# Sliding-window attention layer with a top-two mixture of experts

A Trainium2 kernel in raw Bass, and a series of changes to it. Each change is traced through the code, then its result is given.

The kernel runs an attention layer over `B` = 4 batches in `NU` units of eight query blocks, normalises the result, and scatters each token's row for up to two of `E` = 8 experts through the DRAM tensor `dispatched`. Each expert reads its `CAP` = 320 rows back, applies its three weight matrices on the tensor engine in high and low parts, and scatters the weighted rows to `returned`, from which the final loop adds, normalises and stores each batch. The five engine programs are written by hand in one block: sync loads, GpSimd splits weights and issues the scatters, scalar and vector evacuate PSUM, and scalar issues the output stores. Buffers rotate over two, three or four slots, and only semaphore counts order one engine against another. The expert rows `ye` and the stored rows `zo` use two slots each, with one semaphore per parity for the DMAs that read them.

## The inputs

The reference program's inputs, by name, type and shape:

~~~text
L0_attn_x: float32 [4, 512, 128]
L0_attn_Wq: float32 [128, 128]
L0_attn_bq: float32 [128]
L0_attn_Wk: float32 [128, 128]
L0_attn_bk: float32 [128]
L0_attn_Wv: float32 [128, 128]
L0_attn_bv: float32 [128]
L0_attn_Wo: float32 [128, 128]
L0_attn_bo: float32 [128]
L0_ffn_Wg: float32 [128, 8]
L0_ffn_bg: float32 [8]
L0_ffn_W1: float32 [8, 128, 512]
L0_ffn_W2: float32 [8, 128, 512]
L0_ffn_W3: float32 [8, 512, 128]
~~~

## The kernel

This version passes the check below. Parts that the changes do not touch are left out, as marked.

~~~python
from contextlib import ExitStack
import numpy as np
import concourse.bass as bass
from concourse import mybir
ALU = mybir.AluOpType
ACT = mybir.ActivationFunctionType
AX = mybir.AxisListType.X
F32 = mybir.dt.float32
F32R = mybir.dt.float32r
FP16 = mybir.dt.float16
BF16 = mybir.dt.bfloat16
I32 = mybir.dt.int32
P = 128
B, S, D = 4, 512, 128
T = B * S
NT = T // P
NH, HD = 16, 8
HG, NG = 4, 4
HALF = 16
QB, KW = 32, 64
UB = 8
UT = UB * QB
NU = T // UT
PAIRS = [(0, 2), (1, 3), (4, 6), (5, 7)]
SP = S + 2 * HALF
NTERM = 3
KR = NTERM * HG * HD
OC = 2 * HG * HD + 2
E, H, CAP = 8, 512, 320
HC = H // P
ROW = D + 2
TR = S // P
ROUNDS = NU + 3
BIG = -1.0e30
SCALE = float(HD) ** -0.5
EPS = 1e-5
def constants():
    import ml_dtypes
    bf16 = ml_dtypes.bfloat16
    p = np.arange(P)
    c = {}
    c["c_ident"] = np.eye(P, dtype=np.float32)
    c["c_identb"] = np.eye(P).astype(bf16)
    j, k = np.arange(QB)[:, None, None], np.arange(KW)[None, None, :]
    b = np.arange(S // QB)[None, :, None]
    key = QB * b - HALF + k
    seen = (k >= j) & (k <= j + 2 * HALF) & (key >= 0) & (key < S)
    mask = np.where(seen, 0.0, BIG)
    c["c_mask"] = mask.astype(bf16)
    c["c_onehot"] = (p[None, :] % QB == np.arange(QB)[:, None]).astype(bf16)
    aux = np.zeros((96, 2, 4, NG, P), np.float32)
    for half in range(2):
        for i, pair in enumerate(PAIRS):
            for g in range(NG):
                for s, blk in enumerate(pair):
                    cols = slice(KW * s, KW * s + KW)
                    aux[blk * NG + g, half, i, g, cols] = 1
                    aux[32 + blk * NG + g, half, i, g, cols] = 1
                    aux[64:96, half, i, g, cols] = mask[:, half * UB + blk, :]
    c["c_aux"] = aux.reshape(96, -1).astype(bf16)
    c["c_tri"] = (p[:, None] <= p[None, :]).astype(bf16)
    c["c_merge"] = (p[:, None] % QB == np.arange(QB)[None, :]).astype(np.float16)
    vx = np.zeros((P, 4 * NG, OC), np.float16)
    vx[:KW, :, 64] = 1
    vx[KW:, :, 65] = 1
    c["c_vx"] = vx.reshape(P, -1)
    f = np.zeros((P, 64), np.float32)
    f[:, 0:4] = p[:, None] // QB == np.arange(HG)
    f[:, 4:8] = (p[:, None] % 32) // HD == np.arange(HG)
    f[:, 8:16] = E - np.arange(E)
    f[:, 16:32] = T * 0 + p[:, None] + P * np.arange(NT)
    c["c_small"] = f
    d = np.zeros((E * CAP, ROW), np.float32)
    d[:, D + 1] = 2 * T + np.arange(E * CAP)
    c["c_disp"] = d
    return c
def layer_kernel(nc, x, Wq, bq, Wk, bk, Wv, bv, Wo, bo, Wg, bg, W1, W2, W3,
                 c_ident, c_identb, c_mask, c_onehot, c_aux, c_tri, c_merge, c_vx, c_small, c_disp, out):
    x_d = x.rearrange("b (t p) d -> b p t d", p=P)
    out_d = out.rearrange("b (t p) d -> b p t d", p=P)
    disp = nc.dram_tensor("dispatched", [E * CAP + 2 * T, ROW], F32).ap()
    back = nc.dram_tensor("returned", [2 * T + E * CAP, D], F32).ap()
    order = []
    for u in range(ROUNDS):
        if u < NU:
            if u % 2 == 0:
                order += [("xT", u // 2), ("q", u // 2), ("k", u // 2)]
            order += [("V", u)]
        for j in range(4):
            order += [use for use in after_step(u, j) if use[0] in PSUM_USES]
        if u < NU:
            order += [("mT", u)]
    spare = {use: n for n, use in enumerate(order)}
    with ExitStack() as ctx:
        def sem(name):
            return ctx.enter_context(nc.semaphore(name))
        def sb(name, shape, dt, c=ctx):
            return c.enter_context(nc.sbuf_tensor(name, shape, dt))
        def ps(name, dt=F32):
            return ctx.enter_context(nc.psum_tensor(name, [P, 512], dt))
        w_hi = sb("w_hi", [P, E, 3 * H], F32R)
        w_lo = sb("w_lo", [P, E, 3 * H], F32R)
        w_raw = sb("w_raw", [P, 3, H], F32)
        x2a = sb("x2a", [P, NT, ROW], F32)
# ... lines 105 to 121 left out
        k3 = sb("k3", [KR, 2, NG, SP], FP16, actx)
        qx = sb("qx", [KR, 2, NG, UB, HG * QB], FP16, actx)
        vx_hi = sb("vx_hi", [P, 2, 4 * NG, OC], FP16, actx)
        vx_lo = sb("vx_lo", [P, 2, 4 * NG, OC], FP16, actx)
# ... lines 126 to 140 left out
        identb = sb("identb", [P, P], BF16, actx)
        mask = sb("mask", [QB, S // QB, KW], BF16, actx)
        onehot = sb("onehot", [QB, P], BF16, actx)
        aux = sb("aux", [96, 2, 4, NG, P], BF16, actx)
        tri = sb("tri", [P, P], BF16, actx)
        ones = sb("ones", [P, P], BF16, actx)
        merge = sb("merge", [P, QB], FP16, actx)
        bias = sb("bias", [P, 4], F32, actx)
        bo_row = sb("bo_row", [P, D], F32, actx)
# ... lines 150 to 176 left out
        yT = sb("yT", [P, 2, CAP], F32, ectx)
        ye = sb("ye", [P, 2, 3, D], F32, ectx)
        ret = sb("ret", [P, 3, 3], I32, ectx)
        y01 = sb("y01", [P, 2, 2, TR, D], F32, ectx)
        z = sb("z", [P, 2, TR, D], F32, ectx)
        zo = sb("zo", [P, 2, TR, D], F32, ectx)
        ectx.close()
        s_bank = [ps("s_bank0"), ps("s_bank1")]
# ... lines 185 to 187 left out
        def mb(use):
            return m_bank[spare[use] % 2]
        def count(*use):
            return spare[use] + 1
        x_in = [sem(f"x_in{b}") for b in range(B)]
        wp_in, consts_in, tables_in, wg_in, mT_rows_in = map(sem, ("wp_in", "consts_in", "tables_in", "wg_in", "mT_rows_in"))
        zeroed, dram_set = sem("zeroed"), sem("dram_set")
        wp_split_hi, wp_split = sem("wp_split_hi"), sem("wp_split")
        spare_filled, spare_free = sem("spare_filled"), sem("spare_free")
        xT_hi_done = sem("xT_hi_done")
        qk_hi_done = sem("qk_hi_done")
        q3_in, k3_in = sem("q3_in"), sem("k3_in")
        qx_done = sem("qx_done")
        vx_hi_done = sem("vx_hi_done")
        s_filled, s_maxed = sem("s_filled"), sem("s_maxed")
        nmax_hi, nmax_split = sem("nmax_hi"), sem("nmax_split")
        t_filled, p32_done, p_hi_done, p_lo_done = map(sem, ("t_filled", "p32_done", "p_hi_done", "p_lo_done"))
        o_filled, o32_done, o_hi_done, o_lo_done = map(sem, ("o_filled", "o32_done", "o_hi_done", "o_lo_done"))
        at_hi_done = sem("at_hi_done")
        bo_added = sem("bo_added")
        var_done, rstd_done, x2_done, x2b_done = map(sem, ("var_done", "rstd_done", "x2_done", "x2b_done"))
        gap_done, egap_done, label_done = map(sem, ("gap_done", "egap_done", "label_done"))
        rows_done, sent = sem("rows_done"), [sem(f"sent{i}") for i in range(2)]
        w_in = [sem(f"w_in{i}") for i in range(3)]
        w_hi_done, w_split = sem("w_hi_done"), sem("w_split")
        xe_in = [sem(f"xe_in{i}") for i in range(3)]
        xeT_filled, xeT_hi_done, xeT_split = map(sem, ("xeT_filled", "xeT_hi_done", "xeT_split"))
        ab_filled, gate_done, h_done, h_hi_done, h_split = map(sem, ("ab_filled", "gate_done", "h_done", "h_hi_done", "h_split"))
        w3_done, yT_done, yb_filled, ye_done, ret_done = map(sem, ("w3_done", "yT_done", "yb_filled", "ye_done", "ret_done"))
        returned = [sem("returned_even"), sem("returned_odd")]
        y_in = [sem("y_in0"), sem("y_in1")]
        fin_var, fin_rstd, fin_done = sem("fin_var"), sem("fin_rstd"), sem("fin_done")
        stored = [sem("stored_even"), sem("stored_odd")]
        chain = sem("vector_chain")
        block = ctx.enter_context(nc.Block())
        @block.sync
        def _(sp):
            sp.dma_start(x_sb[:, 0:TR, :], x_d[0]).then_inc(x_in[0], 16)
            for i, w in enumerate((Wq, Wk, Wv, Wo)):
                sp.dma_start(p32[:, 0, i * D:(i + 1) * D], w).then_inc(wp_in, 16)
            for t, src in ((ident[:], c_ident), (small[:], c_small), (identb[:], c_identb),
                           (vx_hi[:, 0].rearrange("p a c -> p (a c)"), c_vx),
                           (vx_hi[:, 1].rearrange("p a c -> p (a c)"), c_vx),
                           (mask[:], c_mask), (onehot[:], c_onehot),
                           (merge[:], c_merge), (tri[:], c_tri),
                           (bias[:, 0:1], bq.rearrange("(a b) -> a b", b=1)),
                           (bias[:, 1:2], bk.rearrange("(a b) -> a b", b=1)),
                           (bias[:, 2:3], bv.rearrange("(a b) -> a b", b=1))):
                sp.dma_start(t, src).then_inc(consts_in, 16)
            for i in range(2):
                sp.dma_start(mT[64:96, i, :], c_onehot).then_inc(mT_rows_in, 16)
            sp.dma_start(aux[:].rearrange("p a b c d -> p (a b c d)"), c_aux).then_inc(tables_in, 16)
            sp.dma_start(wg[:], Wg).then_inc(tables_in, 16)
            sp.dma_start(bo_row[:], bo.partition_broadcast(P)).then_inc(tables_in, 16)
            sp.dma_start(bg_row[:], bg.partition_broadcast(P)).then_inc(tables_in, 16)
            for b in range(1, B):
                sp.dma_start(x_sb[:, b * TR:(b + 1) * TR, :], x_d[b]).then_inc(x_in[b], 16)
            def w_load(n):
                e, part = divmod(n, 3)
                if n >= 3:
                    sp.wait_ge(w_split, n - 2)
                dst, src = w_raw[:, n % 3, :], (W1, W2, W3)[part][e]
                if part == 2:
                    dst, src = dst.rearrange("p (c d) -> p c d", c=HC), src.rearrange("(c p) d -> p c d", p=P)
                sp.dma_start(dst, src).then_inc(w_in[part], 16)
            for u in range(NU):
                if u % 2 == 0:
                    b = u // 2
                    for i, dst in enumerate((q3, k3)):
                        sp.wait_ge(spare_free, count("qk"[i], b))
                        if i == 0 and b >= 1:
                            sp.wait_ge(qx_done, HG * 2 * b)
                        if i == 1 and b >= 2:
                            sp.wait_ge(s_filled, 8 * (b - 1))
                            sp.wait_ge(t_filled, 8 * (b - 1))
                        for g in range(NG):
                            rows = slice(32 * g, 32 * g + 32)
                            for term in range(NTERM):
                                part = qk_lo if term == 1 + i else qk_hi
                                to = (q3[32 * term:32 * term + 32, g, :] if i == 0 else
                                      k3[32 * term:32 * term + 32, b % 2, g, HALF:HALF + S])
                                sp.dma_start(to, part[rows, i, :]).then_inc((q3_in, k3_in)[i], 16)
                if u == 0:
                    sp.dma_start(disp[0:E * CAP, :], c_disp).then_inc(dram_set, 16)
                    sp.wait_ge(zeroed, 1)
                    for i in range(2 * T * D // (P * 1024)):
                        rows = 1024 * P // D
                        sp.dma_start(back[i * rows:(i + 1) * rows, :].rearrange("(p r) d -> p (r d)", p=P),
                                     zero[:]).then_inc(dram_set, 16)
                for i in range(3):
                    w_load(3 * u + i)
            for e in range(E):
                if e == 0:
                    for i in range(2):
                        sp.wait_ge(sent[i], 16 * TR * 2 * 2)
                if e >= 3:
                    sp.wait_ge(ye_done, 3 * (e - 2))
                    sp.wait_ge(ret_done, 2 * (e - 2))
                rows = disp[e * CAP:(e + 1) * CAP, :]
                sp.dma_start(xe[:, e % 3, 0:2, :], rows[0:256, :].rearrange("(j p) d -> p j d", p=P)).then_inc(xe_in[e % 3], 16)
                sp.dma_start(xe[0:64, e % 3, 2, :], rows[256:CAP, :]).then_inc(xe_in[e % 3], 16)
            for i in range(2):
                sp.wait_ge(returned[i], 48 * E // 2)
            for b in range(B):
                if b >= 2:
                    sp.wait_ge(fin_done, TR * (b - 1))
                for i in range(2):
                    src = back[i * T + b * S:i * T + (b + 1) * S, :].rearrange("(t p) d -> p t d", p=P)
                    sp.dma_start(y01[:, b % 2, i], src).then_inc(y_in[b % 2], 16)
            for i in range(2):
                sp.wait_ge(stored[i], 16 * B // 2)
        @block.gpsimd
        def _(gp):
            gp.memset(zero[:], 0.0).then_inc(zeroed, 1)
            gp.memset(mhalf[:], -0.5).then_inc(zeroed, 1)
            gp.memset(ones[:], 1.0).then_inc(zeroed, 1)
            gp.memset(base[:], 0.0).then_inc(zeroed, 1)
            for t in (xT_hi, xT_lo):
                for i in range(2):
                    gp.memset(t[:, i, 0:HALF], 0.0).then_inc(zeroed, 1)
                    gp.memset(t[:, i, HALF + S:SP], 0.0).then_inc(zeroed, 1)
            for i in range(2):
                gp.memset(k3[:, i, :, 0:HALF], 0.0).then_inc(zeroed, 1)
                gp.memset(k3[:, i, :, HALF + S:SP], 0.0).then_inc(zeroed, 1)
            gp.memset(vx_lo[:], 0.0).then_inc(zeroed, 1)
            def w_split_third(n):
                e, part = divmod(n, 3)
                gp.wait_ge(w_in[part], 16 * (e + 1))
                cols = slice(part * H, (part + 1) * H)
                gp.tensor_copy(w_hi[:, e, cols], w_raw[:, n % 3, :]).then_inc(w_hi_done, 1)
                gp.wait_ge(w_hi_done, n + 1)
                gp.tensor_tensor(w_lo[:, e, cols], w_raw[:, n % 3, :], w_hi[:, e, cols].bitcast(F32),
                                 ALU.subtract).then_inc(w_split, 1)
            def o_low(n):
                j = n % 4
                gp.wait_ge(o_hi_done, n + 1)
                gp.tensor_tensor(o_lo[:, j].rearrange("p s (g c) -> p s g c", g=NG),
                                 o32[:, n % 2, :].rearrange("p (g s c) -> p s g c", g=NG, s=2),
                                 o_hi[:, j].rearrange("p s (g c) -> p s g c", g=NG),
                                 ALU.subtract).then_inc(o_lo_done, 1)
            for u in range(ROUNDS):
                if u < NU:
# ... lines 330 to 335 left out
                    for h in range(HG):
                        gp.tensor_scalar(qx[:, u % 2, :, :, h * QB:(h + 1) * QB], src, small[0:KR, 4 + h:5 + h],
                                         1.0, ALU.mult, ALU.mult).then_inc(qx_done, 1)
                if u == 0:
# ... lines 340 to 345 left out
                for j in range(4):
                    if 1 <= u <= NU and j < 3:
                        w_split_third(3 * (u - 1) + j)
                    if 1 <= u <= NU and j >= 1:
                        o_low(4 * (u - 1) + j - 1)
                    for what, i in after_step(u, j):
                        if what == "WO":
                            gp.wait_ge(var_done, i + 1)
                            gp.tensor_tensor(rstd[:, 0:2], vareps[:, 0:2], mhalf[:, 0:2], ALU.pow).then_inc(rstd_done, 1)
                        if what == "RK":
                            if i == 0:
                                gp.wait_ge(dram_set, 16 * 5)
                            gp.wait_ge(rows_done, i + 1)
                            for t in range(TR):
                                for k in range(2):
                                    rows = x2a[:, i * TR + t, :] if k == 0 else x2b[:, t, :]
                                    gp.indirect_dma_start(
                                        disp, bass.IndirectOffsetOnAxis(ap=index[:, k, t:t + 1], axis=0),
                                        rows, None).then_inc(sent[i % 2], 16)
                if 1 <= u <= NU:
                    o_low(4 * (u - 1) + 3)
            for e in range(E):
                gp.wait_ge(ye_done, 3 * (e + 1))
                gp.wait_ge(ret_done, 2 * (e + 1))
                for j in range(3):
                    n = P if j < 2 else 64
                    gp.indirect_dma_start(
                        back, bass.IndirectOffsetOnAxis(ap=ret[0:n, e % 3, j:j + 1], axis=0),
                        ye[0:n, e % 2, j, :], None).then_inc(returned[e % 2], 16)
            for b in range(B):
                gp.wait_ge(fin_var, b + 1)
                gp.tensor_tensor(rstd[:], vareps[:], mhalf[:], ALU.pow).then_inc(fin_rstd, 1)
        @block.scalar
        def _(act):
            def o_high(n):
                act.wait_ge(o32_done, n + 1)
                if n % 4 == 0 and n >= 4:
                    act.wait_ge(spare_filled, count("AT", n // 4 - 1))
                act.activation(o_hi[:, n % 4].rearrange("p s (g c) -> p s g c", g=NG),
                               o32[:, n % 2, :].rearrange("p (g s c) -> p s g c", g=NG, s=2), ACT.Copy).then_inc(o_hi_done, 1)
            act.wait_ge(wp_in, 64)
            act.activation(wp_hi[:].rearrange("p a b -> p (a b)"), p32[:, 0, :], ACT.Copy).then_inc(wp_split_hi, 1)
            act.wait_ge(consts_in, 16 * 12)
            act.wait_ge(zeroed, 17)
            for u in range(ROUNDS):
                if u < NU:
                    if u % 2 == 0:
                        b = u // 2
                        act.wait_ge(spare_filled, count("xT", b))
                        act.activation(xT_hi[:, b % 2, HALF:HALF + S], mb(("xT", b))[:, :], ACT.Copy).then_inc(xT_hi_done, 1)
                        for i, what in enumerate("qk"):
                            act.wait_ge(spare_filled, count(what, b))
                            if b >= 1:
                                act.wait_ge((q3_in, k3_in)[i], 16 * 12 * b)
# ... lines 400 to 432 left out
            def expert_in(e):
                act.wait_ge(xeT_filled, e + 1)
                act.activation(xeT_hi[:, e % 2, :], m_bank[0][:, 0:CAP], ACT.Copy).then_inc(xeT_hi_done, 1)
            def expert_out(e):
                act.wait_ge(w3_done, HC * (e + 1))
                if e >= 2:
                    act.wait_ge(yb_filled, e - 1)
                act.activation(yT[:, e % 2, :], o_bank[e % 2][:, 0:CAP], ACT.Copy).then_inc(yT_done, 1)
            expert_in(0)
            for m in range(HC * E + 4):
                if m < HC * E:
                    act.wait_ge(ab_filled, m + 1)
                    if m >= 2:
                        act.wait_ge(h_done, m - 1)
                    act.activation(gate[:, m % 2, :], s_bank[m % 2][:, 0:CAP], ACT.Silu).then_inc(gate_done, 1)
                if 1 <= m <= HC * E:
                    k = m - 1
                    act.wait_ge(h_done, k + 1)
                    if k >= 4:
                        act.wait_ge(w3_done, k - 3)
                    act.activation(h_hi[:, k % 4, :], h32[:, k % 2, :], ACT.Copy).then_inc(h_hi_done, 1)
                if m % HC == 3 and m // HC + 1 < E:
                    expert_in(m // HC + 1)
                if m % HC == 2 and m >= HC:
                    expert_out(m // HC - 1)
            for b in range(B):
                act.wait_ge(fin_done, TR * (b + 1))
                act.dma_start(out_d[b], zo[:, b % 2]).then_inc(stored[b % 2], 16)
        @block.vector
        def _(ve):
            steps = [0]
            def link(ins):
                steps[0] += 1
                ins.then_inc(chain, 1)
                ve.wait_ge(chain, steps[0])
            ve.wait_ge(wp_split_hi, 1)
            ve.tensor_tensor(wp_lo[:].rearrange("p a b -> p (a b)"), p32[:, 0, :],
                             wp_hi[:].rearrange("p a b -> p (a b)"), ALU.subtract).then_inc(wp_split, 1)
            ve.wait_ge(consts_in, 16 * 12)
            ve.wait_ge(zeroed, 17)
            def low_p(n):
                ve.wait_ge(p_hi_done, n + 1)
                if n >= 2:
                    ve.wait_ge(o_filled, n - 1)
                ve.tensor_tensor(p_lo[:, n % 2, :], p32[:, n % 2, :], p_hi[:, n % 2, :],
                                 ALU.subtract).then_inc(p_lo_done, 1)
            def normalise(n):
                ve.wait_ge(o_filled, n + 1)
                o = o_bank[n % 2][:, 0:NG * OC].rearrange("p (g c) -> p g c", g=NG)
                link(ve.reciprocal(rden[:], o[:, :, 64:66]))
                link(ve.tensor_tensor(rmask[:], rden[:].unsqueeze(3).to_broadcast([P, NG, 2, HG]),
                                      small[:, 0:4].unsqueeze(1).unsqueeze(1).to_broadcast([P, NG, 2, HG]), ALU.mult))
                if n >= 2:
                    ve.wait_ge(o_lo_done, n - 1)
                ve.tensor_tensor(o32[:, n % 2, :].rearrange("p (g a c) -> p g a c", g=NG, a=8),
                                 o[:, :, 0:64].rearrange("p g (a c) -> p g a c", a=8),
                                 rmask[:].rearrange("p g s h -> p g (s h)").unsqueeze(3).to_broadcast([P, NG, 8, HD]),
                                 ALU.mult).then_inc(o32_done, 1)
# ... lines 491 to 507 left out
            def place(b):
# ... lines 509 to 517 left out
                link(ve.tensor_tensor(flat[:], flat[:], slot[:], ALU.add))
                link(ve.tensor_scalar(valid[:], slot[:], float(CAP), None, ALU.is_le))
                tok = small[:, 16 + b * TR:16 + (b + 1) * TR]
                for k in range(2):
                    link(ve.tensor_scalar(slot[:, k, :], tok, float(E * CAP + k * T), None, ALU.add))
                link(ve.tensor_tensor(flat[:], flat[:], slot[:], ALU.subtract))
                link(ve.tensor_tensor(flat[:], flat[:], valid[:], ALU.mult))
# ... lines 525 to 527 left out
                ve.wait_ge(egap_done, b + 1)
                link(ve.tensor_scalar(wgt[:, 0, :], egap[:], 1.0, None, ALU.add))
                xa, xb = x2a[:, b * TR:(b + 1) * TR, D:ROW], x2b[:, :, D:ROW]
                link(ve.reciprocal(xa[:, :, 0], wgt[:, 0, :]))
                link(ve.tensor_tensor(xb[:, :, 0], xa[:, :, 0], egap[:], ALU.mult))
                link(ve.tensor_copy(xa[:, :, 1], tok))
                ve.wait_ge(x2b_done, b + 1)
                ve.tensor_scalar(xb[:, :, 1], tok, float(T), None, ALU.add).then_inc(rows_done, 1)
            for u in range(ROUNDS):
                if u < NU:
# ... lines 538 to 551 left out
                for j in range(4):
# ... lines 553 to 561 left out
                    for what, i in after_step(u, j):
# ... lines 563 to 566 left out
                        if what == "WO":
# ... lines 568 to 576 left out
                            for t in range(2):
                                link(ve.bn_aggr(mv[:, t, :], stats[:, t, :]))
                            ve.tensor_scalar(vareps[:, 0:2], mv[:, 0:2, 1], EPS, None, ALU.add).then_inc(var_done, 1)
                        if what == "XT2":
                            ve.wait_ge(spare_filled, count(what, i))
                            ve.tensor_copy(x2T[:], mb((what, i))[:, :]).then_inc(spare_free, 1)
                        if what == "LG":
                            route(i)
                        if what == "RK":
                            place(i)
                        if what == "norm":
                            ve.wait_ge(rstd_done, i + 1)
                            for t in range(2):
                                ve.tensor_scalar(x2a[:, 2 * i + t, 0:D], res[:, t, :], mv[:, t, 0:1], rstd[:, t:t + 1],
                                                 ALU.subtract, ALU.mult).then_inc(x2_done, 1)
                            ve.wait_ge(x2_done, 2 * i + 2)
                if u < NU:
                    ve.wait_ge(s_maxed, 4 * u + 4)
                    ve.tensor_copy(nmax2[:, 0, :], nmax[:, u % 2, :]).then_inc(nmax_hi, 1)
                    ve.wait_ge(nmax_hi, u + 1)
                    ve.tensor_tensor(nmax2[:, 1, :], nmax[:, u % 2, :], nmax2[:, 0, :], ALU.subtract).then_inc(nmax_split, 1)
                if 1 <= u <= NU:
                    normalise(4 * (u - 1) + 3)
                if u < NU:
                    ve.wait_ge(spare_filled, count("mT", u))
                    ve.tensor_copy(mT[0:64, u % 2, :], mb(("mT", u))[0:64, 0:64].bitcast(BF16)).then_inc(spare_free, 1)
            def expert_in(e):
                ve.wait_ge(xeT_hi_done, e + 1)
                ve.tensor_tensor(xeT_lo[:, e % 2, :], m_bank[0][:, 0:CAP], xeT_hi[:, e % 2, :].bitcast(F32),
                                 ALU.subtract).then_inc(xeT_split, 1)
                if e >= 3:
                    ve.wait_ge(returned[(e - 3) % 2], 48 * ((e - 3) // 2 + 1))
                ve.wait_ge(xe_in[e % 3], 32 * (e // 3 + 1))
                ve.tensor_copy(ret[:, e % 3, 0:2], xe[:, e % 3, 0:2, D + 1]).then_inc(ret_done, 1)
                ve.tensor_copy(ret[0:64, e % 3, 2:3], xe[0:64, e % 3, 2, D + 1:D + 2]).then_inc(ret_done, 1)
            def expert_back(e):
                ve.wait_ge(yb_filled, e + 1)
                if e >= 2:
                    ve.wait_ge(returned[e % 2], 48 * (e // 2))
                for j in range(3):
                    n = P if j < 2 else 64
                    ve.tensor_scalar(ye[0:n, e % 2, j, :], m_bank[1][0:n, j * D:(j + 1) * D], xe[0:n, e % 3, j, D:D + 1],
                                     None, ALU.mult).then_inc(ye_done, 1)
            expert_in(0)
            for m in range(HC * E + 5):
                if m < HC * E:
                    ve.wait_ge(gate_done, m + 1)
                    if m >= 2:
                        ve.wait_ge(h_hi_done, m - 1)
                        ve.wait_ge(h_split, m - 1)
                    ve.tensor_tensor(h32[:, m % 2, :], gate[:, m % 2, :], t_bank[m % 2][:, 0:CAP], ALU.mult).then_inc(h_done, 1)
                if 1 <= m <= HC * E:
                    k = m - 1
                    ve.wait_ge(h_hi_done, k + 1)
                    if k >= 4:
                        ve.wait_ge(w3_done, k - 3)
                    ve.tensor_tensor(h_lo[:, k % 4, :], h32[:, k % 2, :], h_hi[:, k % 4, :].bitcast(F32),
                                     ALU.subtract).then_inc(h_split, 1)
                if m % HC == 3 and m // HC + 1 < E:
                    expert_in(m // HC + 1)
                if m % HC == 0 and m >= 2 * HC:
                    expert_back(m // HC - 2)
            for b in range(B):
                ve.wait_ge(y_in[b % 2], 32 * (b // 2 + 1))
                link(ve.tensor_tensor(z[:, b % 2], y01[:, b % 2, 0], y01[:, b % 2, 1], ALU.add))
                link(ve.tensor_tensor(z[:, b % 2], z[:, b % 2], x2a[:, b * TR:(b + 1) * TR, 0:D], ALU.add))
                for t in range(TR):
                    link(ve.bn_stats(stats[:, t, :], z[:, b % 2, t, :]))
                for t in range(TR):
                    link(ve.bn_aggr(mv[:, t, :], stats[:, t, :]))
                ve.tensor_scalar(vareps[:], mv[:, :, 1], EPS, None, ALU.add).then_inc(fin_var, 1)
                ve.wait_ge(fin_rstd, b + 1)
                if b >= 2:
                    ve.wait_ge(stored[b % 2], 16 * (b // 2))
                for t in range(TR):
                    ve.tensor_scalar(zo[:, b % 2, t, :], z[:, b % 2, t, :], mv[:, t, 0:1], rstd[:, t:t + 1],
                                     ALU.subtract, ALU.mult).then_inc(fin_done, 1)
        @block.tensor
        def _(pe):
            def spare_bank(use):
                if spare[use] >= 2:
                    pe.wait_ge(spare_free, spare[use] - 1)
                return mb(use)
            def scores_q(n):
                u, j = divmod(n, 4)
                if n >= 2:
                    pe.wait_ge(s_maxed, n - 1)
                if j == 0:
                    pe.wait_ge(qx_done, HG * (u + 1))
                    pe.wait_ge(k3_in, 16 * 12 * (u // 2 + 1))
                bank, b, blk = s_bank[n % 2], u // 2, (u % 2) * UB + 2 * j
                pe.matmul(bank[:, :].rearrange("p (s g k) -> p s g k", s=2, g=NG), onehot[:],
                          mask[:, blk:blk + 2, :].unsqueeze(2).to_broadcast([QB, 2, NG, KW]),
                          start=True, stop=False, skip_group_check=True)
                for s in range(2):
                    for g in range(NG):
                        c = (s * NG + g) * KW
                        mm = pe.matmul(bank[:, c:c + KW], qx[:, u % 2, g, 2 * j + s, :],
                                       k3[:, b % 2, g, QB * (blk + s):QB * (blk + s) + KW],
                                       start=False, stop=True, skip_group_check=True)
                mm.then_inc(s_filled, 1)
            def scores_k(n):
# ... lines 679 to 685 left out
                for g in range(NG):
                    pe.matmul(bank[:, g * P:(g + 1) * P], aux[:, half, j, g, :], mT[:, u % 2, :],
                              start=(g == 0), stop=False, skip_group_check=True)
                for s, blk in enumerate(PAIRS[j]):
                    key = QB * (half * UB + blk)
                    for g in range(NG):
                        mm = pe.matmul(bank[KW * s:KW * s + KW, g * P:(g + 1) * P],
# ... lines 693 to 711 left out
            for u in range(ROUNDS):
                if u < NU:
# ... lines 714 to 730 left out
                    for i, (first, _) in enumerate(PAIRS):
                        key = QB * ((u % 2) * UB + first)
                        xh, xl = (t[:, b % 2, key:key + P] for t in (xT_hi, xT_lo))
                        o = m[:, i * D:(i + 1) * D]
# ... lines 735 to 738 left out
                for j in range(4):
# ... lines 740 to 748 left out
                    for what, i in after_step(u, j):
# ... lines 750 to 752 left out
                        if what == "AT":
                            pe.wait_ge(o_lo_done, 4 * i + 4)
                            for k, pair in enumerate(PAIRS):
                                for s, blk in enumerate(pair):
                                    o = m[:, blk * QB:(blk + 1) * QB]
                                    pe.matmul(o, o_hi[:, k, s, :], merge[:], start=True, stop=False)
                                    mm = pe.matmul(o, o_lo[:, k, s, :], merge[:], start=False, stop=True)
# ... lines 760 to 790 left out
            def expert_in(e):
                pe.wait_ge(xe_in[e % 3], 32 * (e // 3 + 1))
                if e == 0:
                    pe.wait_ge(spare_free, len(spare))
                if e >= 1:
                    pe.wait_ge(xeT_split, e)
                for j in range(3):
                    n = P if j < 2 else 64
                    mm = pe.transpose(m_bank[0][:, j * P:j * P + n], xe[0:n, e % 3, j, 0:D], ident[0:n, 0:n])
                mm.then_inc(xeT_filled, 1)
# ... lines 801 to 815 left out
            def down(m):
                e, c = divmod(m, HC)
                pe.wait_ge(h_split, m + 1)
                if c == 0 and e >= 2:
                    pe.wait_ge(yT_done, e - 1)
                cols = slice(2 * H + c * P, 2 * H + (c + 1) * P)
                o = o_bank[e % 2][:, 0:CAP]
                pe.matmul(o, w_hi[:, e, cols], h_hi[:, m % 4, :], start=(c == 0), stop=False)
                pe.matmul(o, w_hi[:, e, cols], h_lo[:, m % 4, :], start=False, stop=False)
                mm = pe.matmul(o, w_lo[:, e, cols], h_hi[:, m % 4, :], start=False, stop=(c == HC - 1))
                mm.then_inc(w3_done, 1)
            def expert_back(e):
                pe.wait_ge(yT_done, e + 1)
                if e >= 1:
                    pe.wait_ge(ye_done, 3 * e)
                for j in range(3):
                    n = P if j < 2 else 64
                    mm = pe.transpose(m_bank[1][0:n, j * D:(j + 1) * D], yT[:, e % 2, j * P:j * P + n], ident[:])
                mm.then_inc(yb_filled, 1)
# ... lines 835 to 844 left out
PSUM_USES = ("AT", "WO", "XT2", "LG", "RK")
def after_step(u, j):
# ... lines 847 to 858 left out
    if 0 <= unit < NU and unit % 2:
        if j == 0:
            uses.append(("LG", unit // 2))
        if j == 1:
            uses.append(("RK", unit // 2))
    return uses
_INS = ["L0_attn_x", "L0_attn_Wq", "L0_attn_bq", "L0_attn_Wk", "L0_attn_bk", "L0_attn_Wv", "L0_attn_bv",
        "L0_attn_Wo", "L0_attn_bo", "L0_ffn_Wg", "L0_ffn_bg", "L0_ffn_W1", "L0_ffn_W2", "L0_ffn_W3"]
def kernel(**inputs):
    import concourse.bacc as bacc
    from concourse.bass_utils import run_bass_kernel_spmd
    nc = bacc.Bacc("TRN2", target_bir_lowering=False, num_devices=1)
    arrays = {name: np.ascontiguousarray(inputs[name]) for name in _INS}
    arrays.update(constants())
    args = [nc.dram_tensor(name, a.shape, mybir.dt.from_np(a.dtype), kind="ExternalInput").ap()
            for name, a in arrays.items()]
    out = nc.dram_tensor("out", [B, S, D], F32, kind="ExternalOutput").ap()
    layer_kernel(nc, *args, out)
    results = run_bass_kernel_spmd(nc, [arrays], core_ids=[0])
    return results.results[0]["out"]
~~~

## The check

Each version is built for the chip and then run in the instruction-level simulator with its race detector on. The run must end, and the outputs must be finite and agree with the reference within bounds. A version can fail by a data race (a PSUM bank conflict among them), a semaphore race, a deadlock, NaN or inf, wrong values, a read of memory that it has not written, or a refusal by the build. The simulator fills memory that was never written with NaN and refuses most reads of bytes that still belong to an earlier tile.

## Change 1, to the kernel above

This one passes the check and is taken as given; a later change starts from it.

~~~diff
--- before.py
+++ after.py
@@ -46,8 +46,8 @@
     key = QB * b - HALF + k
     seen = (k >= j) & (k <= j + 2 * HALF) & (key >= 0) & (key < S)
     mask = np.where(seen, 0.0, BIG)
-    c["c_mask"] = mask.astype(bf16)
-    c["c_onehot"] = (p[None, :] % QB == np.arange(QB)[:, None]).astype(bf16)
+    c["c_mask"] = bf16(mask)
+    c["c_onehot"] = bf16(p[None, :] % QB == np.arange(QB)[:, None])
     aux = np.zeros((96, 2, 4, NG, P), np.float32)
     for half in range(2):
         for i, pair in enumerate(PAIRS):
~~~

## Change 2, on top of change 1

~~~diff
--- before.py
+++ after.py
@@ -35,12 +35,12 @@
 SCALE = float(HD) ** -0.5
 EPS = 1e-5
 def constants():
-    import ml_dtypes
-    bf16 = ml_dtypes.bfloat16
+    def bf16(a):
+        return (np.ascontiguousarray(a, dtype=np.float32).view(np.uint32) >> 16).astype(np.uint16)
     p = np.arange(P)
     c = {}
     c["c_ident"] = np.eye(P, dtype=np.float32)
-    c["c_identb"] = np.eye(P).astype(bf16)
+    c["c_identb"] = bf16(np.eye(P))
     j, k = np.arange(QB)[:, None, None], np.arange(KW)[None, None, :]
     b = np.arange(S // QB)[None, :, None]
     key = QB * b - HALF + k
@@ -57,8 +57,8 @@
                     aux[blk * NG + g, half, i, g, cols] = 1
                     aux[32 + blk * NG + g, half, i, g, cols] = 1
                     aux[64:96, half, i, g, cols] = mask[:, half * UB + blk, :]
-    c["c_aux"] = aux.reshape(96, -1).astype(bf16)
-    c["c_tri"] = (p[:, None] <= p[None, :]).astype(bf16)
+    c["c_aux"] = bf16(aux.reshape(96, -1))
+    c["c_tri"] = bf16(p[:, None] <= p[None, :])
     c["c_merge"] = (p[:, None] % QB == np.arange(QB)[None, :]).astype(np.float16)
     vx = np.zeros((P, 4 * NG, OC), np.float16)
     vx[:KW, :, 64] = 1
@@ -76,6 +76,7 @@
     return c
 def layer_kernel(nc, x, Wq, bq, Wk, bk, Wv, bv, Wo, bo, Wg, bg, W1, W2, W3,
                  c_ident, c_identb, c_mask, c_onehot, c_aux, c_tri, c_merge, c_vx, c_small, c_disp, out):
+    c_identb, c_mask, c_onehot, c_aux, c_tri = (a.bitcast(BF16) for a in (c_identb, c_mask, c_onehot, c_aux, c_tri))
     x_d = x.rearrange("b (t p) d -> b p t d", p=P)
     out_d = out.rearrange("b (t p) d -> b p t d", p=P)
     disp = nc.dram_tensor("dispatched", [E * CAP + 2 * T, ROW], F32).ap()
~~~

The change replaces `ml_dtypes.bfloat16` with a helper that keeps the upper 16 bits of each float32 as `uint16`, and bitcasts the five constants to BF16 inside `layer_kernel`. Two things are to be checked: whether truncation leaves the 0, 1 and `BIG` entries adequate for the masking, and whether `mybir.dt.from_np` and `bitcast(BF16)` carry `uint16` inputs into the BF16 tiles with bits and shapes intact.

The helper converts each array to float32, so a boolean becomes 0.0 or 1.0, then shifts its 32-bit words right by 16. 0.0 gives 0x0000 and 1.0 gives 0x3F80, which as BF16 are exactly 0 and 1. `BIG` is 0xF149F2CA and keeps 0xF149, about -9.95e29. `c_mask` and `c_aux` hold this same value as an additive term. Every query keeps an unmasked key, since `k` = `j + HALF` gives the key `QB * b + j`, inside 0 to 511. The truncated entries are adequate for the masking.

The five arrays made by `bf16` are `c_identb`, `c_mask`, `c_onehot`, `c_aux` and `c_tri`, and the new line rebinds these five in the same order on both sides. `from_np(a.dtype)` declares each as `uint16`, the type of the data supplied. `bitcast(BF16)` maps 2-byte elements to 2-byte elements, so counts, steps and offset stay. The Trainium skill's page "DMA: Bandwidth & Descriptors" lets only GpSimd DMAs cast. These sync DMAs see BF16 on both sides and copy bits unchanged.

Verdict: it passes the check.

Result: the version passed the check.

## Change 3, to the kernel above

~~~diff
--- before.py
+++ after.py
@@ -217,7 +217,7 @@
         returned = [sem("returned_even"), sem("returned_odd")]
         y_in = [sem("y_in0"), sem("y_in1")]
         fin_var, fin_rstd, fin_done = sem("fin_var"), sem("fin_rstd"), sem("fin_done")
-        stored = [sem("stored_even"), sem("stored_odd")]
+        stored = sem("stored")
         chain = sem("vector_chain")
         block = ctx.enter_context(nc.Block())
         @block.sync
@@ -294,8 +294,7 @@
                 for i in range(2):
                     src = back[i * T + b * S:i * T + (b + 1) * S, :].rearrange("(t p) d -> p t d", p=P)
                     sp.dma_start(y01[:, b % 2, i], src).then_inc(y_in[b % 2], 16)
-            for i in range(2):
-                sp.wait_ge(stored[i], 16 * B // 2)
+            sp.wait_ge(stored, 16 * B)
         @block.gpsimd
         def _(gp):
             gp.memset(zero[:], 0.0).then_inc(zeroed, 1)
@@ -457,7 +456,7 @@
                     expert_out(m // HC - 1)
             for b in range(B):
                 act.wait_ge(fin_done, TR * (b + 1))
-                act.dma_start(out_d[b], zo[:, b % 2]).then_inc(stored[b % 2], 16)
+                act.dma_start(out_d[b], zo[:, b % 2]).then_inc(stored, 16)
         @block.vector
         def _(ve):
             steps = [0]
@@ -647,7 +646,7 @@
                 ve.tensor_scalar(vareps[:], mv[:, :, 1], EPS, None, ALU.add).then_inc(fin_var, 1)
                 ve.wait_ge(fin_rstd, b + 1)
                 if b >= 2:
-                    ve.wait_ge(stored[b % 2], 16 * (b // 2))
+                    ve.wait_ge(stored, 16 * (b - 1))
                 for t in range(TR):
                     ve.tensor_scalar(zo[:, b % 2, t, :], z[:, b % 2, t, :], mv[:, t, 0:1], rstd[:, t:t + 1],
                                      ALU.subtract, ALU.mult).then_inc(fin_done, 1)
~~~

The change merges the even and odd `stored` semaphores into one, which all four output stores increment, and rewrites the waits as running totals. Two things are to be checked: whether `stored` reaching `16 * (b - 1)` proves that the store of batch `b - 2` has finished reading `zo[:, b % 2]`, and whether the final wait for `16 * B` covers every store to `out_d`.

Each `act.dma_start(out_d[b], zo[:, b % 2])` adds 16 to `stored`. The loop's only wait is `act.wait_ge(fin_done, TR * (b + 1))`, which is 4 for batch 0 and 8 for batch 1; the scalar engine does not wait for store 0 before it issues store 1. The vector engine has issued the eight instructions that bring `fin_done` to 8 before it begins batch 2, where it waits for `16 * (b - 1)` = 16. Both stores can be in flight then.

The Trainium skill's page "DMA: Bandwidth & Descriptors" states that each engine of a DMA posts its own +1, and that two DMAs in flight on one semaphore can fill each other's count. A 128-partition store uses 16 engines. Eight engines that have finished both stores give 16 while the other eight still owe their share of store 0. The wait does not prove that `zo[:, 0]` has been read, and batch 2's `ve.tensor_scalar(zo[:, b % 2, t, :], ...)` may overwrite it.

The final wait needs 64, which is all of 4 × 16 increments, so it does cover every store. The wait in batch 2 is a race on `stored`.

Verdict: it fails with a semaphore race.

Result: the version failed with a semaphore race.

~~~text
SemaphoreRace: DVE (I-2579) waits for semaphore $173 stored >= 16, which can be met by Activation (I-1277) (incremented it to 16) and also by Activation (I-1279) (incremented it to 32): on hardware the wait may pass after either.
~~~

## Change 4, to the kernel above

~~~diff
--- before.py
+++ after.py
@@ -214,10 +214,10 @@
         xeT_filled, xeT_hi_done, xeT_split = map(sem, ("xeT_filled", "xeT_hi_done", "xeT_split"))
         ab_filled, gate_done, h_done, h_hi_done, h_split = map(sem, ("ab_filled", "gate_done", "h_done", "h_hi_done", "h_split"))
         w3_done, yT_done, yb_filled, ye_done, ret_done = map(sem, ("w3_done", "yT_done", "yb_filled", "ye_done", "ret_done"))
-        returned = [sem("returned_even"), sem("returned_odd")]
+        returned = sem("returned_rows")
         y_in = [sem("y_in0"), sem("y_in1")]
         fin_var, fin_rstd, fin_done = sem("fin_var"), sem("fin_rstd"), sem("fin_done")
-        stored = [sem("stored_even"), sem("stored_odd")]
+        stored = sem("stored")
         chain = sem("vector_chain")
         block = ctx.enter_context(nc.Block())
         @block.sync
@@ -286,16 +286,14 @@
                 rows = disp[e * CAP:(e + 1) * CAP, :]
                 sp.dma_start(xe[:, e % 3, 0:2, :], rows[0:256, :].rearrange("(j p) d -> p j d", p=P)).then_inc(xe_in[e % 3], 16)
                 sp.dma_start(xe[0:64, e % 3, 2, :], rows[256:CAP, :]).then_inc(xe_in[e % 3], 16)
-            for i in range(2):
-                sp.wait_ge(returned[i], 48 * E // 2)
+            sp.wait_ge(returned, 16 * 3 * E)
             for b in range(B):
                 if b >= 2:
                     sp.wait_ge(fin_done, TR * (b - 1))
                 for i in range(2):
                     src = back[i * T + b * S:i * T + (b + 1) * S, :].rearrange("(t p) d -> p t d", p=P)
                     sp.dma_start(y01[:, b % 2, i], src).then_inc(y_in[b % 2], 16)
-            for i in range(2):
-                sp.wait_ge(stored[i], 16 * B // 2)
+            sp.wait_ge(stored, 16 * B)
         @block.gpsimd
         def _(gp):
             gp.memset(zero[:], 0.0).then_inc(zeroed, 1)
@@ -371,7 +369,7 @@
                     n = P if j < 2 else 64
                     gp.indirect_dma_start(
                         back, bass.IndirectOffsetOnAxis(ap=ret[0:n, e % 3, j:j + 1], axis=0),
-                        ye[0:n, e % 2, j, :], None).then_inc(returned[e % 2], 16)
+                        ye[0:n, e % 2, j, :], None).then_inc(returned, 16)
             for b in range(B):
                 gp.wait_ge(fin_var, b + 1)
                 gp.tensor_tensor(rstd[:], vareps[:], mhalf[:], ALU.pow).then_inc(fin_rstd, 1)
@@ -457,7 +455,7 @@
                     expert_out(m // HC - 1)
             for b in range(B):
                 act.wait_ge(fin_done, TR * (b + 1))
-                act.dma_start(out_d[b], zo[:, b % 2]).then_inc(stored[b % 2], 16)
+                act.dma_start(out_d[b], zo[:, b % 2]).then_inc(stored, 16)
         @block.vector
         def _(ve):
             steps = [0]
@@ -605,14 +603,14 @@
                 ve.tensor_tensor(xeT_lo[:, e % 2, :], m_bank[0][:, 0:CAP], xeT_hi[:, e % 2, :].bitcast(F32),
                                  ALU.subtract).then_inc(xeT_split, 1)
                 if e >= 3:
-                    ve.wait_ge(returned[(e - 3) % 2], 48 * ((e - 3) // 2 + 1))
+                    ve.wait_ge(returned, 48 * (e - 2))
                 ve.wait_ge(xe_in[e % 3], 32 * (e // 3 + 1))
                 ve.tensor_copy(ret[:, e % 3, 0:2], xe[:, e % 3, 0:2, D + 1]).then_inc(ret_done, 1)
                 ve.tensor_copy(ret[0:64, e % 3, 2:3], xe[0:64, e % 3, 2, D + 1:D + 2]).then_inc(ret_done, 1)
             def expert_back(e):
                 ve.wait_ge(yb_filled, e + 1)
                 if e >= 2:
-                    ve.wait_ge(returned[e % 2], 48 * (e // 2))
+                    ve.wait_ge(returned, 48 * (e - 1))
                 for j in range(3):
                     n = P if j < 2 else 64
                     ve.tensor_scalar(ye[0:n, e % 2, j, :], m_bank[1][0:n, j * D:(j + 1) * D], xe[0:n, e % 3, j, D:D + 1],
@@ -647,7 +645,7 @@
                 ve.tensor_scalar(vareps[:], mv[:, :, 1], EPS, None, ALU.add).then_inc(fin_var, 1)
                 ve.wait_ge(fin_rstd, b + 1)
                 if b >= 2:
-                    ve.wait_ge(stored[b % 2], 16 * (b // 2))
+                    ve.wait_ge(stored, 16 * (b - 1))
                 for t in range(TR):
                     ve.tensor_scalar(zo[:, b % 2, t, :], z[:, b % 2, t, :], mv[:, t, 0:1], rstd[:, t:t + 1],
                                      ALU.subtract, ALU.mult).then_inc(fin_done, 1)
~~~

The change merges the even and odd semaphores of `returned` and of `stored` into one each, with cumulative wait counts. Two things are to be checked: whether `returned` reaching `48 * (e - 1)` or `48 * (e - 2)` proves that the scatters using the `ye` or `ret` slot have completed, and whether `stored` reaching `16 * (b - 1)` proves that the earlier store from `zo[:, b % 2]` has completed.

Each expert's three scatters add 48 to `returned`, and GpSimd issues them once `ye_done` reaches `3 * (e + 1)` and `ret_done` reaches `2 * (e + 1)`, without waiting for earlier ones. `expert_in(e)` runs at `m` = 4e - 1, when `expert_back` has run only for experts 0 to e - 3. Its `48 * (e - 2)` is therefore every increment issued, and it holds. `expert_back(e)` runs at `m` = 4e + 8; for `e` up to 6 an earlier `expert_in` has already established its count.

After `expert_in(7)`, at `m` = 27 with 240, no `expert_in` remains. `expert_back(5)` and `expert_back(6)` run at `m` = 28 and 32, so both experts' scatters may be in flight when `expert_back(7)` waits for 288. The Trainium skill's page "DMA: Bandwidth & Descriptors" lets DMAs sharing a semaphore fill each other's counts. Expert 6 can supply part of the missing 48 while expert 5 still reads `ye[:, 1]`, which expert 7 overwrites.

`stored` has a second fault: at batch 2 its count of 16 can mix stores 0 and 1. The vector program reaches that loop only after the experts.

Verdict: it fails with a semaphore race.

Result: the version failed with a semaphore race.

~~~text
SemaphoreRace: DVE (I-2497) waits for semaphore $166 returned_rows >= 288, which can be met by Pool (I-691) (incremented it to 256), Pool (I-694) (incremented it to 272), Pool (I-697) (incremented it to 288) and also by Pool (I-702) (incremented it to 304), Pool (I-705) (incremented it to 320), Pool (I-708) (incremented it to 336): on hardware the wait may pass after either.
~~~
